# A change to a kernel

A Trainium2 kernel in raw Bass. Each change is traced through the code before it is run; then its result is given, and at the end why.

## The inputs

From the reference program:

~~~python
kernel_name = 'mk_conv_preact_d1_conv_nhwc384_r2_fe2ccc'
_drawn_inputs = setup_inputs
def setup_inputs(seed: int=0):
    np.random.seed(seed)
    _w = jnp.asarray
    def _rec_inputs():
        import jax
        import jax.numpy as jnp
        _gk = jax.random.key(seed)
        x = -0.0001204 + 0.9999 * jax.random.normal(jax.random.fold_in(_gk, 1), (8, 56, 88, 192), jnp.float32)
        return x
    x = _rec_inputs()
    def _L0_conv_setup():
        import jax, jax.numpy as jnp
        import numpy as np
        WH, WW = (7, 11)
        NUM_HEADS = 8
        key = jax.random.key(seed)
        ks = jax.random.split(key, 5)
        B, H, W, C = (8, 56, 88, 192)
        x = jax.random.normal(ks[0], (B, H, W, C), dtype=jnp.float32)
        s = 1.0 / np.sqrt(C)
        qkv_w = jax.random.normal(ks[1], (C, 3 * C), dtype=jnp.float32) * s
        qkv_b = jax.random.normal(ks[2], (3 * C,), dtype=jnp.float32) * 0.02
        proj_w = jax.random.normal(ks[3], (C, C), dtype=jnp.float32) * s
        proj_b = jax.random.normal(ks[4], (C,), dtype=jnp.float32) * 0.02
        return {'x': x, 'qkv_w': qkv_w, 'qkv_b': qkv_b, 'proj_w': proj_w, 'proj_b': proj_b}
    _L0_conv_all = _L0_conv_setup()
    _L0_conv_in = {k: v for k, v in _L0_conv_all.items() if k in ('qkv_w', 'qkv_b', 'proj_w', 'proj_b')}
    del _L0_conv_all
    return {'x': x, 'L0_conv_qkv_w': _L0_conv_in['qkv_w'], 'L0_conv_qkv_b': _L0_conv_in['qkv_b'], 'L0_conv_proj_w': _L0_conv_in['proj_w'], 'L0_conv_proj_b': _L0_conv_in['proj_b']}
def setup_inputs(seed=0):
    import zlib
    import numpy as np
    out = dict(_drawn_inputs(seed))
    spreads = {}
    factors = {'L0_conv_qkv_b': 2.72, 'L0_conv_proj_b': 2.989}
    for name, (base, spread) in spreads.items():
        noise = np.random.default_rng([zlib.crc32(name.encode()), seed]).standard_normal(out[name].shape)
        drawn = base * np.exp(spread * noise) if base else spread * noise
        out[name] = jnp.asarray(drawn.astype(out[name].dtype))
    for name, factor in factors.items():
        out[name] = (out[name] * factor).astype(out[name].dtype)
    return out
~~~

## The kernel

This version passes the check below. Parts that the changes do not touch are left out, as marked.

~~~python
import math
from contextlib import ExitStack
import concourse.bass as bass
from concourse import mybir
F32 = mybir.dt.float32
F16 = mybir.dt.float16
BF16 = mybir.dt.bfloat16
ALU = mybir.AluOpType
ACT = mybir.ActivationFunctionType
AXIS = mybir.AxisListType
RMAX = bass.bass_isa.ReduceOp.max
BATCH, HEIGHT, WIDTH, CH = 8, 56, 88, 192
WIN_H, WIN_W = 7, 11
TOK = WIN_H * WIN_W
TOKE = TOK + 1
HEADS, HD = 8, 24
GROUPS, GCH = 32, 6
EPS = 1e-5
NWC = WIDTH // WIN_W
STRIPS = 2
ROWS = STRIPS * WIN_H
PART = ROWS * NWC
BLOCKS = BATCH * HEIGHT // ROWS
BLOCKS_IMG = HEIGHT // ROWS
WINS = STRIPS * NWC
PAIRS = WINS // 2
N_PAIRS = BLOCKS * PAIRS
PAIRS_IMG = BLOCKS_IMG * PAIRS
TILES = WIN_W
COLS = WINS * TOK
CA, CB = 128, CH - 128
ROW_G, NG, NJ = 32, 4, 2
AUG = HD + 1
FULL = 128
PAD = FULL - TOK
NUM = 4 * TOK
HALF = 2 * WIN_W
N_PART = HALF * GCH // 2
SAMPLES = 4 * PART
DEN_P, DEN_F = 88, 14
STEP_TILES = [(0, 2), (2, 2), (4, 2), (6, 1), (7, 1), (8, 1), (9, 1), (10, 1)]
X_LEAD = PAIRS + 2
SPLIT_LEAD = X_LEAD + 1
NORM_LEAD = SPLIT_LEAD + 1
AV_LAG = 1
NUM_LAG = 2
BACK_LAG = 3
O_LAG = 5
P_LAG = PAIRS + O_LAG
FIRST, END = -NORM_LEAD, N_PAIRS + P_LAG
V_BUFS, NUM_BUFS, INV_BUFS = 4, 6, 4
AUG_ONE = 32768.0
MARGIN = 4.0
BIAS_ROOM = 64.0
LOG_SHIFT = math.log(64.0)
A_HI, B_HI2, A_LO, B_LO1 = range(4)
LO = CH
ONE = 2 * CH
def exists(index, limit=N_PAIRS):
    return 0 <= index < limit
def stat_groups(slot):
    out = []
    for g in range(1, BATCH):
        base = g * PAIRS_IMG
        for h, first in ((0, base - 52), (1, base - 36)):
            for n in range(GROUPS):
                at = first + n // 2
                if at < FIRST:
                    at = FIRST + (2 * (at - first) + n % 2) // 4
                if at == slot:
                    out.append((g, h, n))
    return out
M1, M2, ROOT, RSTD = 20, 18, 16, 15
def image_at(slot, lead):
    g, r = divmod(slot + lead, PAIRS_IMG)
    return g if r == 0 and 1 <= g < BATCH else None
def window_attention(nc, x, qkv_w, qkv_b, proj_w, proj_b, out):
    x_rows = x.rearrange("b (s r) (w c) d -> (b s) (r w) (c d)", r=ROWS, c=WIN_W)
    x_blk = x.rearrange("b (s r) (w c) d -> (b s) w r (c d)", r=ROWS, c=WIN_W)
    out_blk = out.rearrange("b (s r) (w c) d -> (b s) w r (c d)", r=ROWS, c=WIN_W)
    den_dram = nc.dram_tensor("den_dram", (INV_BUFS, NG, NUM), F32, kind="Internal").ap()
    with ExitStack() as ctx:
        def sb(name, shape, dt=F32):
            return ctx.enter_context(nc.sbuf_tensor(name, shape, dt))
        def sem(name):
            return ctx.enter_context(nc.semaphore(name))
# ... lines 87 to 89 left out
        ones = sb("ones", [128, 128])
# ... lines 91 to 93 left out
        W = ("hiA", "loA", "B", "Bb")
# ... lines 95 to 103 left out
        mean_all, rstd_all = sb("mean_all", [PART, BATCH * GROUPS]), sb("rstd_all", [PART, BATCH * GROUPS])
        st_sum, st_var, st_log = sb("st_sum", [PART, GROUPS]), sb("st_var", [PART, GROUPS]), sb("st_log", [PART, GROUPS])
        st_root, newton = sb("st_root", [PART, GROUPS]), sb("newton", [PART, GROUPS])
        st_dev, st_sq = sb("st_dev", [PART, 2, GROUPS, 2]), sb("st_sq", [PART, 2, GROUPS, 2])
        x_norm = [sb(f"x_norm{p}", [PART, TILES, CH]) for p in range(2)]
        x_split = [sb(f"x_split{p}", [PART, TILES, 2 * CH + CB], F16) for p in range(2)]
        y_blk = [sb(f"y_blk{p}", [PART, TILES, CH]) for p in range(2)]
        xT = [sb(f"xT{p}", [128, 4, COLS + PAD], F16) for p in range(2)]
        oT_hi = [sb(f"oT_hi{p}", [128, NJ, TILES, PART], F16) for p in range(2)]
# ... lines 113 to 115 left out
        q_hi, q_lo = sb_qk("q_hi"), sb_qk("q_lo")
        k_hi = [sb_qk(f"k_hi{p}") for p in range(2)]
        k_lo = [sb_qk(f"k_lo{p}") for p in range(2)]
        v_all = [sb(f"v_all{p}", [TOK, 2 * HEADS, ROW_G]) for p in range(V_BUFS)]
        neg_max = sb("neg_max", [TOK, 4, NG, ROW_G], BF16)
        probs = [sb(f"probs{p}", [TOK, NG, 4 * TOK]) for p in range(2)]
        num = [sb(f"num{p}", [128, NUM]) for p in range(NUM_BUFS)]
        den = [sb(f"den{p}", [DEN_P, DEN_F]) for p in range(2)]
        inv = [sb(f"inv{p}", [DEN_P, DEN_F]) for p in range(2)]
        inv_all = [sb(f"inv_all{p}", [128, NUM]) for p in range(INV_BUFS)]
        o32 = [sb(f"o32_{p}", [128, NUM]) for p in range(2)]
        ps_s = ctx.enter_context(nc.psum_tensor("ps_s", [128, NG, 512], F32))
        ps_q = ctx.enter_context(nc.psum_tensor("ps_q", [128, 512], F32))
        ps_k = ctx.enter_context(nc.psum_tensor("ps_k", [128, 512], F32))
        ps_a = ctx.enter_context(nc.psum_tensor("ps_a", [128, 512], F32))
        ps_b = ctx.enter_context(nc.psum_tensor("ps_b", [128, 512], F32))
        ps_k16 = ps_k[:, :].bitcast(F16)
        pe_scores, pe_scoresT, pe_max = sem("pe_scores"), sem("pe_scoresT"), sem("pe_max_added")
        pe_q, pe_k, pe_v = sem("pe_q"), sem("pe_k"), sem("pe_v")
        pe_av, pe_proj, pe_xT = sem("pe_av"), sem("pe_proj"), sem("pe_xT")
        act_k, act_exp, act_xT, act_v = sem("act_k"), sem("act_exp"), sem("act_xT"), sem("act_v")
        act_num, act_oT, act_x = sem("act_num"), sem("act_oT"), sem("act_x")
        dve_max, dve_q_hi, dve_q, dve_k = sem("dve_max"), sem("dve_q_hi"), sem("dve_q"), sem("dve_k")
        dve_inv, dve_out = sem("dve_inv"), sem("dve_out")
        pool_o, pool_oT, pool_x = sem("pool_o"), sem("pool_oT"), sem("pool_x")
        pool_centred, pool_norm = sem("pool_centred"), sem("pool_norm")
        dma_den = [sem(f"dma_den{p}") for p in range(2)]
        dma_inv = [sem(f"dma_inv{p}") for p in range(2)]
        dma_inv_all = [sem(f"dma_inv_all{p}") for p in range(INV_BUFS)]
        dma_x = [sem(f"dma_x{p}") for p in range(2)]
        dma_y = [sem(f"dma_y{p}") for p in range(2)]
# ... lines 147 to 150 left out
        setup_chain, stat_read, stat_dev = sem("setup_chain"), sem("stat_read"), sem("stat_dev")
        pe_mean, pe_var, stat_var, act_log, act_root = sem("pe_mean"), sem("pe_var"), sem("stat_var"), sem("act_log"), sem("act_root")
        stats_done = sem("stats_done")
        def reach(eng, semaphore, count):
            if count > 0:
                eng.wait_ge(semaphore, count)
        def parity(s):
            return (s // PAIRS) % 2
        def x_step(bufs, s):
            t0, n = STEP_TILES[s % PAIRS]
            return bufs[parity(s)][:, t0:t0 + n, :]
        def xT_tokens(buf, c):
            return xT[buf][:, :, 0:COLS].rearrange("p k (v c r) -> p k v c r", v=WINS, c=WIN_W)[:, :, :, c, :]
# ... lines 164 to 173 left out
        def heads(t):
            return t[:, 0:4 * TOKE].rearrange("p (a n) -> p a n", a=4)[:, :, 0:TOK]
        def of_image(table, g):
            return table[:, g * GROUPS:(g + 1) * GROUPS]
        block = ctx.enter_context(nc.Block())
        @block.sync
        def _(sp):
# ... lines 181 to 190 left out
            for i in range(FIRST, END):
                p = i - NUM_LAG
                if exists(p):
                    sp.wait_ge(act_num, p + 1)
                    sp.dma_start(den[p % 2][:, :], num[p % NUM_BUFS][HD:128:ROW_G, :]).then_inc(dma_den[p % 2], 16)
                b = i - BACK_LAG
                if exists(b):
                    sp.wait_ge(dma_inv[b % 2], 16 * (b // 2 + 1))
                    reach(sp, pool_o, b - INV_BUFS + 1)
                    for g in range(NG):
                        sp.dma_start(inv_all[b % INV_BUFS][ROW_G * g:ROW_G * (g + 1), :],
                                     den_dram[b % INV_BUFS, g:g + 1, :].broadcast_to([ROW_G, NUM]))\
                            .then_inc(dma_inv_all[b % INV_BUFS], 16)
                if exists(p):
                    sp.wait_ge(dve_inv, p + 1)
                    reach(sp, pool_o, p - INV_BUFS + 1)
                    sp.dma_start(den_dram[p % INV_BUFS, :, :].rearrange("g (a e) -> (g a) e", e=DEN_F), inv[p % 2][:, :])\
                        .then_inc(dma_inv[p % 2], 16)
            for p in range(2):
                sp.wait_ge(dma_out[p], 16 * (BLOCKS // 2))
        @block.gpsimd
        def _(pool):
# ... lines 213 to 217 left out
            nc.gpsimd.affine_select(out=ident[:, :], in_=ident[:, :], compare_op=ALU.not_equal, fill=1.0,
                                    base=0, pattern=[[-1, 128]], channel_multiplier=1).then_inc(pool_const, 1)
            for p in range(2):
                nc.gpsimd.memset(x_split[p][:, :, ONE:ONE + CB], 1.0)
            pool.wait_ge(weights_big, 1)
            nc.gpsimd.partition_all_reduce(big[:, :], big_own[:, :], 128, RMAX).then_inc(weights_big, 1)
            def of_group(table, g, n):
                return of_image(table, g).unsqueeze(1).unsqueeze(3).broadcast_to([PART, n, GROUPS, GCH])
            for i in range(FIRST, END):
# ... lines 227 to 229 left out
                    nc.gpsimd.tensor_tensor(o32[o % 2][:, :], num[o % NUM_BUFS][:, :], inv_all[o % INV_BUFS][:, :], ALU.mult)\
                        .then_inc(pool_o, 1)
                n = i + NORM_LEAD
                if exists(n):
                    g = n // PAIRS_IMG
                    if n % PAIRS_IMG == 0:
                        pool.wait_ge(stats_done, g + 1)
                    if n % PAIRS == 0:
                        pool.wait_ge(dma_x[parity(n)], 16 * (n // PAIRS // 2 + 1))
                    tiles = STEP_TILES[n % PAIRS][1]
                    x4 = x_step(x_norm, n).rearrange("p c (g k) -> p c g k", k=GCH)
                    nc.gpsimd.tensor_tensor(x4, x4, of_group(mean_all, g, tiles), ALU.subtract).then_inc(pool_centred, 1)
                    pool.wait_ge(pool_centred, n + 1)
                    nc.gpsimd.tensor_tensor(x4, x4, of_group(rstd_all, g, tiles), ALU.mult).then_inc(pool_norm, 1)
                x_s = i + SPLIT_LEAD
                if exists(x_s):
                    pool.wait_ge(act_x, x_s + 1)
                    xs = x_step(x_split, x_s)
                    nc.gpsimd.tensor_tensor(xs[:, :, LO:2 * CH], x_step(x_norm, x_s), xs[:, :, 0:CH], ALU.subtract)\
                        .then_inc(pool_x, 1)
                if exists(o):
                    pool.wait_ge(act_oT, o + 1)
# ... lines 252 to 254 left out
        def _(act):
# ... lines 256 to 291 left out
            for i in range(FIRST, END):
# ... lines 293 to 298 left out
                if exists(x_s):
                    act.wait_ge(pe_xT, x_s + 1)
                    t0, n = STEP_TILES[x_s % PAIRS]
                    for c in range(n):
                        last = nc.scalar.activation(xT_tokens(parity(x_s), t0 + c), xT_psum(c), ACT.Copy)
                    last.then_inc(act_xT, 1)
                k = i + 1
                if exists(k):
                    act.wait_ge(pe_k, k + 1)
                    nc.scalar.activation(heads(k_hi[k % 2]), heads(ps_k), ACT.Copy).then_inc(act_k, 1)
                x_s = i + SPLIT_LEAD
                if exists(x_s):
                    act.wait_ge(pool_norm, x_s + 1)
                    nc.scalar.activation(x_step(x_split, x_s)[:, :, 0:CH], x_step(x_norm, x_s), ACT.Copy)\
                        .then_inc(act_x, 1)
                v = i + 1
                if exists(v):
                    act.wait_ge(pe_v, v + 1)
                    nc.scalar.activation(v_all[v % V_BUFS][:, :, 0:HD],
                                         ps_a[0:TOK, 0:2 * CH].rearrange("p (h d) -> p h d", d=HD), ACT.Copy)\
                        .then_inc(act_v, 1)
                o = i - O_LAG
                if exists(o):
                    act.wait_ge(pool_o, o + 1)
                    reach(act, pe_proj, o // PAIRS * PAIRS - PAIRS)
# ... lines 324 to 349 left out
        def _(dve):
            chained = [0]
            def link(instruction):
                chained[0] += 1
                instruction.then_inc(setup_chain, 1)
                dve.wait_ge(setup_chain, chained[0])
            tt, ts, copy = nc.vector.tensor_tensor, nc.vector.tensor_scalar, nc.vector.tensor_copy
            memset = nc.vector.memset
            def group_stats(g, h, n):
                if n == 0:
                    dve.wait_ge(dma_stat[h], 2 * 16 * (g + 1))
                last = nc.vector.bn_stats(stat6[g % 2][:, h, n, :], x_stat[h][:, :, GCH * n:GCH * (n + 1)])
                if n == GROUPS - 1:
                    last.then_inc(stat_read, 1)
            def deviations(g):
                dve.wait_ge(pe_mean, g + 1)
                sums = ps_b[0:PART, 0:4 * GROUPS].rearrange("p (h g e) -> p g h e", h=2, e=2)
                link(nc.vector.tensor_reduce(st_sum[:, :], sums, AXIS.XY, ALU.add))
                mean = of_image(mean_all, g)
                link(ts(mean, st_sum[:, :], 1.0 / SAMPLES, None, ALU.mult))
                parts = stat6[g % 2][:, :, :, :].rearrange("p h g (e t) -> p h g e t", e=2)
                for h in range(2):
                    last = tt(st_dev[:, h, :, :], parts[:, h, :, :, 1], mean.unsqueeze(2).broadcast_to([PART, GROUPS, 2]),
                              ALU.subtract)
                link(last)
                link(tt(st_sq[:, :, :, :], st_dev[:, :, :, :], st_dev[:, :, :, :], ALU.mult))
                for h in range(2):
                    last = nc.vector.scalar_tensor_tensor(out=st_dev[:, h, :, :], in0=st_sq[:, h, :, :], scalar=float(N_PART),
                                                          in1=parts[:, h, :, :, 2], op0=ALU.mult, op1=ALU.add)
                last.then_inc(stat_dev, 1)
            def variance(g):
                dve.wait_ge(pe_var, g + 1)
                sums = ps_b[0:PART, 0:4 * GROUPS].rearrange("p (h g e) -> p g h e", h=2, e=2)
                link(nc.vector.tensor_reduce(st_sum[:, :], sums, AXIS.XY, ALU.add))
                ts(st_var[:, :], st_sum[:, :], 1.0 / (SAMPLES * N_PART), EPS, ALU.mult, ALU.add).then_inc(stat_var, 1)
            def newton_root(g):
                dve.wait_ge(act_root, g + 1)
                dve.wait_ge(stat_var, g + 1)
                link(tt(newton[:, :], st_root[:, :], st_root[:, :], ALU.mult))
                link(tt(newton[:, :], newton[:, :], st_var[:, :], ALU.mult))
                link(ts(newton[:, :], newton[:, :], -0.5, 1.5, ALU.mult, ALU.add))
                tt(of_image(rstd_all, g), st_root[:, :], newton[:, :], ALU.mult).then_inc(stats_done, 1)
# ... lines 392 to 416 left out
            link(nc.vector.tensor_reduce(big_own[:, :], big_parts[:, :, :], AXIS.X, ALU.max))
            link(ts(big_own[:, :], big_own[:, :], 1e-30, None, ALU.max))
            ts(big_own[:, 0:2], big_own[:, 0:2], MARGIN, None, ALU.mult).then_inc(weights_big, 1)
            for n in range(GROUPS):
                group_stats(0, 0, n)
            dve.wait_ge(weights_big, 2)
            link(nc.vector.reciprocal(scale_inv[:, :], big[:, 2:3]))
            link(ts(bp_big[:, :], bp_big[:, :], 1.0 / BIAS_ROOM, None, ALU.mult))
# ... lines 425 to 464 left out
            dve.wait_ge(pool_const, 5)
            copy(ident16[:, :], ident[:, :])
            ts(ident_aug[:, :], ident[0:TOK, 0:TOK], 1.0 / AUG_ONE, None, ALU.mult).then_inc(setup_w, 1)
            for n in range(GROUPS):
                group_stats(0, 1, n)
            deviations(0)
            variance(0)
            newton_root(0)
            for i in range(FIRST, END):
                g = image_at(i, M1 - 1)
                if g is not None:
                    deviations(g)
                g = image_at(i, M2 - 1)
                if g is not None:
                    variance(g)
                if exists(i):
                    dve.wait_ge(pe_scores, i + 1)
                    nc.vector.tensor_reduce(neg_max[:, :, :, HD:HD + 1].rearrange("p a g e -> p g (a e)"),
                                            scores(), AXIS.X, ALU.max, negate=True).then_inc(dve_max, 1)
                k = i + 1
                if exists(k):
                    dve.wait_ge(act_k, k + 1)
                    tt(heads(k_lo[k % 2]), heads(ps_k), heads(k_hi[k % 2]), ALU.subtract).then_inc(dve_k, 1)
                if exists(i):
                    dve.wait_ge(pe_max, i + 1)
                    tt(heads(q_lo), heads(ps_q), heads(q_hi), ALU.subtract).then_inc(dve_q, 1)
                p = i - NUM_LAG
                if exists(p):
                    dve.wait_ge(dma_den[p % 2], 16 * (p // 2 + 1))
                    reach(dve, dma_inv[p % 2], 16 * (p // 2))
                    nc.vector.reciprocal(inv[p % 2][:, :], den[p % 2][:, :]).then_inc(dve_inv, 1)
                for job in stat_groups(i):
                    group_stats(*job)
                q = i + 1
                if exists(q):
                    dve.wait_ge(pe_q, q + 1)
                    copy(heads(q_hi), heads(ps_q)).then_inc(dve_q_hi, 1)
                r = i - P_LAG
                if exists(r):
                    dve.wait_ge(pe_proj, r + 1)
# ... lines 505 to 507 left out
                    nc.vector.scalar_tensor_tensor(
                        out=y, in0=ps_b[0:PART, 0:STEP_TILES[r % PAIRS][1] * CH].rearrange("p (c d) -> p c d", d=CH),
                        scalar=out_scale[0:PART, :], in1=y, op0=ALU.mult, op1=ALU.add).then_inc(dve_out, 1)
                g = image_at(i, RSTD)
                if g is not None:
                    newton_root(g)
        @block.tensor
        def _(pe):
            mm = nc.tensor.matmul
            def means(g):
                pe.wait_ge(stat_read, 2 * g + 2)
                rhs = stat6[g % 2][:, :, :, :].rearrange("p h g (e t) -> p (h g e) t", e=2)[:, :, 1]
                mm(ps_b[0:PART, 0:4 * GROUPS], ones[0:PART, 0:PART], rhs, start=True, stop=True).then_inc(pe_mean, 1)
            def squares(g):
                pe.wait_ge(stat_dev, g + 1)
                mm(ps_b[0:PART, 0:4 * GROUPS], ones[0:PART, 0:PART], st_dev[:, :, :, :].rearrange("p h g e -> p (h g e)"),
                   start=True, stop=True).then_inc(pe_var, 1)
            pe.wait_ge(pool_const, 5)
            means(0)
            squares(0)
            pe.wait_ge(setup_w, 2)
            pe.wait_ge(dma_bias, 2 * 16)
            reach(pe, stat_var, 1)
# ... lines 531 to 534 left out
            PASSES = ((A_HI, "hiA"), (A_HI, "loA"), (A_LO, "hiA"), (B_HI2, "B"), (B_LO1, "Bb"))
            def qk_projection(bank, which, j, s):
                at = 2 * (s % PAIRS) * TOK
                dst = bank[:, 2 * j * TOKE:2 * (j + 1) * TOKE].rearrange("p (w n) -> p w n", w=2)[:, :, 0:TOK]
                return products(dst, [(wqk[w][:, 2 * which + j, :, :].rearrange("p g e -> p (g e)"),
                                       xT[parity(s)][:, c, at:at + 2 * TOK]) for c, w in PASSES], first=j == 0)
            def v_projection(s):
                for w in range(2):
                    at = (2 * (s % PAIRS) + w) * TOK
                    last = products(ps_a[:, w * CH:(w + 1) * CH],
                                    [(xT[parity(s)][:, c, at:at + FULL], wv[k][:, :]) for c, k in PASSES], first=w == 0)
                return last
            def project(r, c):
                t0 = STEP_TILES[r % PAIRS][0]
                hi, lo = oT_hi[parity(r)], oT_lo[parity(r)]
                passes = []
                for j in range(NJ):
                    passes += [(hi[:, j, t0 + c, :], wp_hi[:, j, :]), (hi[:, j, t0 + c, :], wp_lo[:, j, :]),
                               (lo[:, j, t0 + c, :], wp_hi[:, j, :])]
                return products(ps_b[0:PART, c * CH:(c + 1) * CH], passes, first=c == 0)
            def attention_output(s):
                for w in range(2):
                    for j in range(NJ):
                        for g in range(NG):
                            at = (2 * w + j) * TOK
                            o = ps_a[ROW_G * g:ROW_G * (g + 1), 2 * j * TOK:2 * (j + 1) * TOK]\
                                .rearrange("p (c w r) -> p c w r", c=WIN_W, w=2)[:, :, w, :]
                            last = mm(o, v_all[s % V_BUFS][:, HEADS * w + NG * j + g, :], probs[s % 2][:, g, at:at + TOK],
                                      start=True, stop=True, skip_group_check=True)
                return last
            def rows(g):
                return slice(ROW_G * g, ROW_G * g + AUG)
            def transposed_scores(s, pairs, begins):
                for k, q in pairs:
                    for w in range(2):
                        for j in range(NJ):
                            a, at = (2 * j + w) * TOKE, (2 * w + j) * TOKE
                            for g in range(NG):
                                last = mm(ps_s[:, g, at:at + TOK], k[rows(g), a:a + FULL], q[rows(g), a:a + TOK],
                                          start=begins, stop=False, skip_group_check=True)
                            begins = False
                return last
            for i in range(FIRST, END):
                r = i - P_LAG
                if exists(i):
                    pe.wait_ge(dve_q_hi, i + 1)
                    pe.wait_ge(act_k, i + 1)
                    reach(pe, act_exp, i)
                    for w in range(2):
                        for j in range(NJ):
                            a, at = (2 * j + w) * TOKE, (2 * w + j) * TOKE
                            for g in range(NG):
                                last = mm(ps_s[:, g, at:at + TOK], q_hi[rows(g), a:a + FULL],
                                          k_hi[i % 2][rows(g), a:a + TOK], start=w == 0 and j == 0, stop=True,
                                          skip_group_check=True)
                    last.then_inc(pe_scores, 1)
                k = i + 1
                if exists(k):
                    reach(pe, act_xT, min(i + X_LEAD, N_PAIRS))
                    reach(pe, dve_k, k)
                    qk_projection(ps_k, 1, 0, k)
                    qk_projection(ps_k, 1, 1, k).then_inc(pe_k, 1)
                v = i + 1
                if exists(v):
                    reach(pe, act_num, i - NUM_LAG + 1)
                    reach(pe, act_v, v)
                    v_projection(v).then_inc(pe_v, 1)
                if exists(i):
                    pe.wait_ge(dve_max, i + 1)
                    for w in range(2):
# ... lines 605 to 608 left out
                    last.then_inc(pe_max, 1)
                    pe.wait_ge(dve_k, i + 1)
                    transposed_scores(i, ((k_hi[i % 2], q_hi), (k_lo[i % 2], q_hi)), True)
                if exists(r):
                    reach(pe, dve_out, r)
                    reach(pe, pool_oT, r // PAIRS * PAIRS + PAIRS)
                    if image_at(i, M1 - 1) is not None:
                        reach(pe, stat_dev, image_at(i, M1 - 1) + 1)
                    if image_at(i, M2 - 1) is not None:
                        reach(pe, stat_var, image_at(i, M2 - 1) + 1)
                    last = project(r, 0)
                    if STEP_TILES[r % PAIRS][1] == 1:
                        last.then_inc(pe_proj, 1)
                if exists(i):
                    pe.wait_ge(dve_q, i + 1)
                    transposed_scores(i, ((k_hi[i % 2], q_lo),), False).then_inc(pe_scoresT, 1)
                if exists(r) and STEP_TILES[r % PAIRS][1] == 2:
                    project(r, 1).then_inc(pe_proj, 1)
                q = i + 1
                if exists(q):
                    reach(pe, dve_q, q)
                    qk_projection(ps_q, 0, 0, q)
                    qk_projection(ps_q, 0, 1, q).then_inc(pe_q, 1)
                a = i - AV_LAG
                if exists(a):
                    pe.wait_ge(act_exp, a + 1)
                    reach(pe, act_v, min(i + 2, N_PAIRS))
                    reach(pe, act_num, a)
                    attention_output(a).then_inc(pe_av, 1)
                x_s = i + X_LEAD
                if exists(x_s):
                    reach(pe, dve_k, i + 2)
                    reach(pe, act_xT, x_s)
                    pe.wait_ge(pool_x, x_s + 1)
                    t0, n = STEP_TILES[x_s % PAIRS]
                    for c in range(n):
                        src = x_split[parity(x_s)]
                        for chunk, rows_to, cols in ((A_HI, slice(0, 128), slice(0, CA)),
                                                     (B_HI2, slice(0, CB), slice(CA, CH)),
                                                     (B_HI2, slice(CB, 128), slice(CA, CH)),
                                                     (A_LO, slice(0, 128), slice(LO, LO + CA)),
                                                     (B_LO1, slice(0, 128), slice(LO + CA, ONE + CB))):
                            at = (4 * c + chunk) * PART
                            last = nc.tensor.transpose(ps_k16[rows_to, at:at + PART], src[:, t0 + c, cols],
                                                       ident16[0:PART, 0:PART])
                    last.then_inc(pe_xT, 1)
                g = image_at(i, M1)
                if g is not None:
                    reach(pe, dve_out, r + 1)
                    means(g)
                g = image_at(i, M2)
                if g is not None:
                    reach(pe, dve_out, r + 1)
                    squares(g)
def kernel(x, L0_conv_qkv_w, L0_conv_qkv_b, L0_conv_proj_w, L0_conv_proj_b):
    import numpy as np
    import concourse.bacc as bacc
# ... lines 666 to 669 left out
    args = [nc.dram_tensor(name, a.shape, mybir.dt.from_np(a.dtype), kind="ExternalInput").ap()
            for name, a in arrays.items()]
    out = nc.dram_tensor("out", (BATCH, HEIGHT, WIDTH, CH), F32, kind="ExternalOutput").ap()
# ... lines 673 to 676 left out
~~~

## The check

Each version is built for the chip and then run in the instruction-level simulator with its race detector on. The run must end, and the outputs must be finite and agree with the reference within bounds. A version can fail by a data race, a semaphore race, a deadlock, NaN or inf, wrong values, a read of memory that it has not written, or a refusal by the build. The simulator fills memory that was never written with NaN and refuses most reads of bytes that still belong to an earlier tile. The race detector takes semaphore waits and drains, with what follows from them, as order. Queue order serves between TensorE's matmuls and transposes, except in the row-tile case below; on another engine it does not order a compute instruction's write after an earlier compute instruction's read, whatever the distance. It also counts as data races, when nothing orders them, two engines on one PSUM bank and 32-partition quadrant, reads included; two matmuls from different row tiles of one tiling mode into one bank and quadrant; and two Pool instructions in which different Q7 cores both read or both write the same 16 partitions, the cores being counted from each operand's start partition. A wait on an engine's compute instruction covers its earlier compute instructions. Most reads of SBUF or PSUM bytes last written under another tensor's name are refused, padding included.

## Change 1, to the kernel above

~~~diff
--- before.py
+++ after.py
@@ -37,25 +37,26 @@
 HALF = 2 * WIN_W
 N_PART = HALF * GCH // 2
 SAMPLES = 4 * PART
-DEN_P, DEN_F = 88, 14
+DEN_P, DEN_F = 44, 28
 STEP_TILES = [(0, 2), (2, 2), (4, 2), (6, 1), (7, 1), (8, 1), (9, 1), (10, 1)]
 X_LEAD = PAIRS + 2
 SPLIT_LEAD = X_LEAD + 1
 NORM_LEAD = SPLIT_LEAD + 1
 AV_LAG = 1
 NUM_LAG = 2
-BACK_LAG = 3
-O_LAG = 5
+INV_LAG = 4
+BACK_LAG = 5
+O_LAG = 8
 P_LAG = PAIRS + O_LAG
 FIRST, END = -NORM_LEAD, N_PAIRS + P_LAG
-V_BUFS, NUM_BUFS, INV_BUFS = 4, 6, 4
+V_BUFS, NUM_BUFS, DEN_BUFS, INV_BUFS, ROW_BUFS = 4, 8, 4, 4, 8
 AUG_ONE = 32768.0
 MARGIN = 4.0
 BIAS_ROOM = 64.0
 LOG_SHIFT = math.log(64.0)
 A_HI, B_HI2, A_LO, B_LO1 = range(4)
-LO = CH
-ONE = 2 * CH
+STAT = 512 - 4 * GROUPS
+HI2, LO, ONE = CH, CH + CB, 2 * CH + CB
 def exists(index, limit=N_PAIRS):
     return 0 <= index < limit
 def stat_groups(slot):
@@ -78,7 +79,7 @@
     x_rows = x.rearrange("b (s r) (w c) d -> (b s) (r w) (c d)", r=ROWS, c=WIN_W)
     x_blk = x.rearrange("b (s r) (w c) d -> (b s) w r (c d)", r=ROWS, c=WIN_W)
     out_blk = out.rearrange("b (s r) (w c) d -> (b s) w r (c d)", r=ROWS, c=WIN_W)
-    den_dram = nc.dram_tensor("den_dram", (INV_BUFS, NG, NUM), F32, kind="Internal").ap()
+    den_dram = nc.dram_tensor("den_dram", (ROW_BUFS, NG, NUM), F32, kind="Internal").ap()
     with ExitStack() as ctx:
         def sb(name, shape, dt=F32):
             return ctx.enter_context(nc.sbuf_tensor(name, shape, dt))
@@ -106,7 +107,7 @@
         st_root, newton = sb("st_root", [PART, GROUPS]), sb("newton", [PART, GROUPS])
         st_dev, st_sq = sb("st_dev", [PART, 2, GROUPS, 2]), sb("st_sq", [PART, 2, GROUPS, 2])
         x_norm = [sb(f"x_norm{p}", [PART, TILES, CH]) for p in range(2)]
-        x_split = [sb(f"x_split{p}", [PART, TILES, 2 * CH + CB], F16) for p in range(2)]
+        x_split = [sb(f"x_split{p}", [PART, TILES, 4 * CA], F16) for p in range(2)]
         y_blk = [sb(f"y_blk{p}", [PART, TILES, CH]) for p in range(2)]
         xT = [sb(f"xT{p}", [128, 4, COLS + PAD], F16) for p in range(2)]
         oT_hi = [sb(f"oT_hi{p}", [128, NJ, TILES, PART], F16) for p in range(2)]
@@ -120,8 +121,8 @@
         neg_max = sb("neg_max", [TOK, 4, NG, ROW_G], BF16)
         probs = [sb(f"probs{p}", [TOK, NG, 4 * TOK]) for p in range(2)]
         num = [sb(f"num{p}", [128, NUM]) for p in range(NUM_BUFS)]
-        den = [sb(f"den{p}", [DEN_P, DEN_F]) for p in range(2)]
-        inv = [sb(f"inv{p}", [DEN_P, DEN_F]) for p in range(2)]
+        den = [sb(f"den{p}", [DEN_P, DEN_F]) for p in range(DEN_BUFS)]
+        inv = [sb(f"inv{p}", [DEN_P, DEN_F]) for p in range(DEN_BUFS)]
         inv_all = [sb(f"inv_all{p}", [128, NUM]) for p in range(INV_BUFS)]
         o32 = [sb(f"o32_{p}", [128, NUM]) for p in range(2)]
         ps_s = ctx.enter_context(nc.psum_tensor("ps_s", [128, NG, 512], F32))
@@ -138,9 +139,10 @@
         dve_max, dve_q_hi, dve_q, dve_k = sem("dve_max"), sem("dve_q_hi"), sem("dve_q"), sem("dve_k")
         dve_inv, dve_out = sem("dve_inv"), sem("dve_out")
         pool_o, pool_oT, pool_x = sem("pool_o"), sem("pool_oT"), sem("pool_x")
+        dve_centred0, dve_norm0, pool_dup = sem("dve_centred0"), sem("dve_norm0"), sem("pool_dup")
         pool_centred, pool_norm = sem("pool_centred"), sem("pool_norm")
-        dma_den = [sem(f"dma_den{p}") for p in range(2)]
-        dma_inv = [sem(f"dma_inv{p}") for p in range(2)]
+        dma_den = [sem(f"dma_den{p}") for p in range(DEN_BUFS)]
+        dma_inv = [sem(f"dma_inv{p}") for p in range(DEN_BUFS)]
         dma_inv_all = [sem(f"dma_inv_all{p}") for p in range(INV_BUFS)]
         dma_x = [sem(f"dma_x{p}") for p in range(2)]
         dma_y = [sem(f"dma_y{p}") for p in range(2)]
@@ -192,20 +194,22 @@
                 p = i - NUM_LAG
                 if exists(p):
                     sp.wait_ge(act_num, p + 1)
-                    sp.dma_start(den[p % 2][:, :], num[p % NUM_BUFS][HD:128:ROW_G, :]).then_inc(dma_den[p % 2], 16)
+                    reach(sp, dve_inv, p - DEN_BUFS + 1)
+                    sp.dma_start(den[p % DEN_BUFS][:, :], num[p % NUM_BUFS][HD:128:ROW_G, :]).then_inc(dma_den[p % DEN_BUFS], 16)
                 b = i - BACK_LAG
                 if exists(b):
-                    sp.wait_ge(dma_inv[b % 2], 16 * (b // 2 + 1))
+                    sp.wait_ge(dma_inv[b % DEN_BUFS], 16 * (b // DEN_BUFS + 1))
                     reach(sp, pool_o, b - INV_BUFS + 1)
                     for g in range(NG):
                         sp.dma_start(inv_all[b % INV_BUFS][ROW_G * g:ROW_G * (g + 1), :],
-                                     den_dram[b % INV_BUFS, g:g + 1, :].broadcast_to([ROW_G, NUM]))\
+                                     den_dram[b % ROW_BUFS, g:g + 1, :].broadcast_to([ROW_G, NUM]))\
                             .then_inc(dma_inv_all[b % INV_BUFS], 16)
-                if exists(p):
-                    sp.wait_ge(dve_inv, p + 1)
-                    reach(sp, pool_o, p - INV_BUFS + 1)
-                    sp.dma_start(den_dram[p % INV_BUFS, :, :].rearrange("g (a e) -> (g a) e", e=DEN_F), inv[p % 2][:, :])\
-                        .then_inc(dma_inv[p % 2], 16)
+                d = i - INV_LAG
+                if exists(d):
+                    sp.wait_ge(dve_inv, d + 1)
+                    reach(sp, pool_o, d - ROW_BUFS + 1)
+                    sp.dma_start(den_dram[d % ROW_BUFS, :, :].rearrange("g (a e) -> (g a) e", e=DEN_F), inv[d % DEN_BUFS][:, :])\
+                        .then_inc(dma_inv[d % DEN_BUFS], 16)
             for p in range(2):
                 sp.wait_ge(dma_out[p], 16 * (BLOCKS // 2))
         @block.gpsimd
@@ -218,7 +222,7 @@
             nc.gpsimd.affine_select(out=ident[:, :], in_=ident[:, :], compare_op=ALU.not_equal, fill=1.0,
                                     base=0, pattern=[[-1, 128]], channel_multiplier=1).then_inc(pool_const, 1)
             for p in range(2):
-                nc.gpsimd.memset(x_split[p][:, :, ONE:ONE + CB], 1.0)
+                nc.gpsimd.memset(x_split[p][:, :, ONE:], 1.0)
             pool.wait_ge(weights_big, 1)
             nc.gpsimd.partition_all_reduce(big[:, :], big_own[:, :], 128, RMAX).then_inc(weights_big, 1)
             def of_group(table, g, n):
@@ -230,22 +234,23 @@
                     nc.gpsimd.tensor_tensor(o32[o % 2][:, :], num[o % NUM_BUFS][:, :], inv_all[o % INV_BUFS][:, :], ALU.mult)\
                         .then_inc(pool_o, 1)
                 n = i + NORM_LEAD
-                if exists(n):
+                if exists(n) and n >= PAIRS:
                     g = n // PAIRS_IMG
-                    if n % PAIRS_IMG == 0:
+                    if n % PAIRS_IMG == 0 or n == PAIRS:
                         pool.wait_ge(stats_done, g + 1)
                     if n % PAIRS == 0:
                         pool.wait_ge(dma_x[parity(n)], 16 * (n // PAIRS // 2 + 1))
                     tiles = STEP_TILES[n % PAIRS][1]
                     x4 = x_step(x_norm, n).rearrange("p c (g k) -> p c g k", k=GCH)
                     nc.gpsimd.tensor_tensor(x4, x4, of_group(mean_all, g, tiles), ALU.subtract).then_inc(pool_centred, 1)
-                    pool.wait_ge(pool_centred, n + 1)
+                    pool.wait_ge(pool_centred, n - PAIRS + 1)
                     nc.gpsimd.tensor_tensor(x4, x4, of_group(rstd_all, g, tiles), ALU.mult).then_inc(pool_norm, 1)
                 x_s = i + SPLIT_LEAD
                 if exists(x_s):
                     pool.wait_ge(act_x, x_s + 1)
                     xs = x_step(x_split, x_s)
-                    nc.gpsimd.tensor_tensor(xs[:, :, LO:2 * CH], x_step(x_norm, x_s), xs[:, :, 0:CH], ALU.subtract)\
+                    nc.gpsimd.tensor_copy(xs[:, :, HI2:LO], xs[:, :, CA:CH])
+                    nc.gpsimd.tensor_tensor(xs[:, :, LO:ONE], x_step(x_norm, x_s), xs[:, :, 0:CH], ALU.subtract)\
                         .then_inc(pool_x, 1)
                 if exists(o):
                     pool.wait_ge(act_oT, o + 1)
@@ -302,13 +307,12 @@
                     for c in range(n):
                         last = nc.scalar.activation(xT_tokens(parity(x_s), t0 + c), xT_psum(c), ACT.Copy)
                     last.then_inc(act_xT, 1)
-                k = i + 1
-                if exists(k):
-                    act.wait_ge(pe_k, k + 1)
-                    nc.scalar.activation(heads(k_hi[k % 2]), heads(ps_k), ACT.Copy).then_inc(act_k, 1)
                 x_s = i + SPLIT_LEAD
                 if exists(x_s):
-                    act.wait_ge(pool_norm, x_s + 1)
+                    if x_s < PAIRS:
+                        act.wait_ge(dve_norm0, 1)
+                    else:
+                        act.wait_ge(pool_norm, x_s - PAIRS + 1)
                     nc.scalar.activation(x_step(x_split, x_s)[:, :, 0:CH], x_step(x_norm, x_s), ACT.Copy)\
                         .then_inc(act_x, 1)
                 v = i + 1
@@ -317,6 +321,10 @@
                     nc.scalar.activation(v_all[v % V_BUFS][:, :, 0:HD],
                                          ps_a[0:TOK, 0:2 * CH].rearrange("p (h d) -> p h d", d=HD), ACT.Copy)\
                         .then_inc(act_v, 1)
+                k = i + 1
+                if exists(k):
+                    act.wait_ge(pe_k, k + 1)
+                    nc.scalar.activation(heads(k_hi[k % 2]), heads(ps_k), ACT.Copy).then_inc(act_k, 1)
                 o = i - O_LAG
                 if exists(o):
                     act.wait_ge(pool_o, o + 1)
@@ -363,7 +371,7 @@
                     last.then_inc(stat_read, 1)
             def deviations(g):
                 dve.wait_ge(pe_mean, g + 1)
-                sums = ps_b[0:PART, 0:4 * GROUPS].rearrange("p (h g e) -> p g h e", h=2, e=2)
+                sums = ps_q[0:PART, STAT:STAT + 4 * GROUPS].rearrange("p (h g e) -> p g h e", h=2, e=2)
                 link(nc.vector.tensor_reduce(st_sum[:, :], sums, AXIS.XY, ALU.add))
                 mean = of_image(mean_all, g)
                 link(ts(mean, st_sum[:, :], 1.0 / SAMPLES, None, ALU.mult))
@@ -379,7 +387,7 @@
                 last.then_inc(stat_dev, 1)
             def variance(g):
                 dve.wait_ge(pe_var, g + 1)
-                sums = ps_b[0:PART, 0:4 * GROUPS].rearrange("p (h g e) -> p g h e", h=2, e=2)
+                sums = ps_q[0:PART, STAT:STAT + 4 * GROUPS].rearrange("p (h g e) -> p g h e", h=2, e=2)
                 link(nc.vector.tensor_reduce(st_sum[:, :], sums, AXIS.XY, ALU.add))
                 ts(st_var[:, :], st_sum[:, :], 1.0 / (SAMPLES * N_PART), EPS, ALU.mult, ALU.add).then_inc(stat_var, 1)
             def newton_root(g):
@@ -417,8 +425,20 @@
             link(nc.vector.tensor_reduce(big_own[:, :], big_parts[:, :, :], AXIS.X, ALU.max))
             link(ts(big_own[:, :], big_own[:, :], 1e-30, None, ALU.max))
             ts(big_own[:, 0:2], big_own[:, 0:2], MARGIN, None, ALU.mult).then_inc(weights_big, 1)
-            for n in range(GROUPS):
-                group_stats(0, 0, n)
+            for h in range(2):
+                for n in range(GROUPS):
+                    group_stats(0, h, n)
+            deviations(0)
+            variance(0)
+            newton_root(0)
+            dve.wait_ge(dma_x[0], 16)
+            dve.wait_ge(stats_done, 1)
+            x4 = x_norm[0][:, :, :].rearrange("p c (g k) -> p c g k", k=GCH)
+            def of_group(table):
+                return of_image(table, 0).unsqueeze(1).unsqueeze(3).broadcast_to([PART, TILES, GROUPS, GCH])
+            tt(x4, x4, of_group(mean_all), ALU.subtract).then_inc(dve_centred0, 1)
+            dve.wait_ge(dve_centred0, 1)
+            tt(x4, x4, of_group(rstd_all), ALU.mult).then_inc(dve_norm0, 1)
             dve.wait_ge(weights_big, 2)
             link(nc.vector.reciprocal(scale_inv[:, :], big[:, 2:3]))
             link(ts(bp_big[:, :], bp_big[:, :], 1.0 / BIAS_ROOM, None, ALU.mult))
@@ -465,40 +485,11 @@
             dve.wait_ge(pool_const, 5)
             copy(ident16[:, :], ident[:, :])
             ts(ident_aug[:, :], ident[0:TOK, 0:TOK], 1.0 / AUG_ONE, None, ALU.mult).then_inc(setup_w, 1)
-            for n in range(GROUPS):
-                group_stats(0, 1, n)
-            deviations(0)
-            variance(0)
-            newton_root(0)
             for i in range(FIRST, END):
-                g = image_at(i, M1 - 1)
-                if g is not None:
-                    deviations(g)
-                g = image_at(i, M2 - 1)
-                if g is not None:
-                    variance(g)
                 if exists(i):
                     dve.wait_ge(pe_scores, i + 1)
                     nc.vector.tensor_reduce(neg_max[:, :, :, HD:HD + 1].rearrange("p a g e -> p g (a e)"),
                                             scores(), AXIS.X, ALU.max, negate=True).then_inc(dve_max, 1)
-                k = i + 1
-                if exists(k):
-                    dve.wait_ge(act_k, k + 1)
-                    tt(heads(k_lo[k % 2]), heads(ps_k), heads(k_hi[k % 2]), ALU.subtract).then_inc(dve_k, 1)
-                if exists(i):
-                    dve.wait_ge(pe_max, i + 1)
-                    tt(heads(q_lo), heads(ps_q), heads(q_hi), ALU.subtract).then_inc(dve_q, 1)
-                p = i - NUM_LAG
-                if exists(p):
-                    dve.wait_ge(dma_den[p % 2], 16 * (p // 2 + 1))
-                    reach(dve, dma_inv[p % 2], 16 * (p // 2))
-                    nc.vector.reciprocal(inv[p % 2][:, :], den[p % 2][:, :]).then_inc(dve_inv, 1)
-                for job in stat_groups(i):
-                    group_stats(*job)
-                q = i + 1
-                if exists(q):
-                    dve.wait_ge(pe_q, q + 1)
-                    copy(heads(q_hi), heads(ps_q)).then_inc(dve_q_hi, 1)
                 r = i - P_LAG
                 if exists(r):
                     dve.wait_ge(pe_proj, r + 1)
@@ -508,23 +499,47 @@
                     nc.vector.scalar_tensor_tensor(
                         out=y, in0=ps_b[0:PART, 0:STEP_TILES[r % PAIRS][1] * CH].rearrange("p (c d) -> p c d", d=CH),
                         scalar=out_scale[0:PART, :], in1=y, op0=ALU.mult, op1=ALU.add).then_inc(dve_out, 1)
+                if exists(i):
+                    dve.wait_ge(pe_max, i + 1)
+                    tt(heads(q_lo), heads(ps_q), heads(q_hi), ALU.subtract).then_inc(dve_q, 1)
+                k = i + 1
+                if exists(k):
+                    dve.wait_ge(act_k, k + 1)
+                    tt(heads(k_lo[k % 2]), heads(ps_k), heads(k_hi[k % 2]), ALU.subtract).then_inc(dve_k, 1)
+                d = i - INV_LAG
+                if exists(d):
+                    dve.wait_ge(dma_den[d % DEN_BUFS], 16 * (d // DEN_BUFS + 1))
+                    reach(dve, dma_inv[d % DEN_BUFS], 16 * (d // DEN_BUFS))
+                    nc.vector.reciprocal(inv[d % DEN_BUFS][:, :], den[d % DEN_BUFS][:, :]).then_inc(dve_inv, 1)
+                for job in stat_groups(i):
+                    group_stats(*job)
+                q = i + 1
+                if exists(q):
+                    dve.wait_ge(pe_q, q + 1)
+                    copy(heads(q_hi), heads(ps_q)).then_inc(dve_q_hi, 1)
+                g = image_at(i, M1)
+                if g is not None:
+                    deviations(g)
+                g = image_at(i, M2)
+                if g is not None:
+                    variance(g)
                 g = image_at(i, RSTD)
                 if g is not None:
                     newton_root(g)
         @block.tensor
         def _(pe):
             mm = nc.tensor.matmul
-            def means(g):
+            def means(g, begins=False):
                 pe.wait_ge(stat_read, 2 * g + 2)
                 rhs = stat6[g % 2][:, :, :, :].rearrange("p h g (e t) -> p (h g e) t", e=2)[:, :, 1]
-                mm(ps_b[0:PART, 0:4 * GROUPS], ones[0:PART, 0:PART], rhs, start=True, stop=True).then_inc(pe_mean, 1)
-            def squares(g):
+                mm(ps_q[0:PART, STAT:STAT + 4 * GROUPS], ones[0:PART, 0:PART], rhs, start=begins, stop=True, skip_group_check=True).then_inc(pe_mean, 1)
+            def squares(g, begins=False):
                 pe.wait_ge(stat_dev, g + 1)
-                mm(ps_b[0:PART, 0:4 * GROUPS], ones[0:PART, 0:PART], st_dev[:, :, :, :].rearrange("p h g e -> p (h g e)"),
-                   start=True, stop=True).then_inc(pe_var, 1)
+                mm(ps_q[0:PART, STAT:STAT + 4 * GROUPS], ones[0:PART, 0:PART], st_dev[:, :, :, :].rearrange("p h g e -> p (h g e)"),
+                   start=begins, stop=True, skip_group_check=True).then_inc(pe_var, 1)
             pe.wait_ge(pool_const, 5)
-            means(0)
-            squares(0)
+            means(0, True)
+            squares(0, True)
             pe.wait_ge(setup_w, 2)
             pe.wait_ge(dma_bias, 2 * 16)
             reach(pe, stat_var, 1)
@@ -552,15 +567,14 @@
                     passes += [(hi[:, j, t0 + c, :], wp_hi[:, j, :]), (hi[:, j, t0 + c, :], wp_lo[:, j, :]),
                                (lo[:, j, t0 + c, :], wp_hi[:, j, :])]
                 return products(ps_b[0:PART, c * CH:(c + 1) * CH], passes, first=c == 0)
-            def attention_output(s):
-                for w in range(2):
-                    for j in range(NJ):
-                        for g in range(NG):
-                            at = (2 * w + j) * TOK
-                            o = ps_a[ROW_G * g:ROW_G * (g + 1), 2 * j * TOK:2 * (j + 1) * TOK]\
-                                .rearrange("p (c w r) -> p c w r", c=WIN_W, w=2)[:, :, w, :]
-                            last = mm(o, v_all[s % V_BUFS][:, HEADS * w + NG * j + g, :], probs[s % 2][:, g, at:at + TOK],
-                                      start=True, stop=True, skip_group_check=True)
+            def attention_output(s, w):
+                for j in range(NJ):
+                    for g in range(NG):
+                        at = (2 * w + j) * TOK
+                        o = ps_a[ROW_G * g:ROW_G * (g + 1), 2 * j * TOK:2 * (j + 1) * TOK]\
+                            .rearrange("p (c w r) -> p c w r", c=WIN_W, w=2)[:, :, w, :]
+                        last = mm(o, v_all[s % V_BUFS][:, HEADS * w + NG * j + g, :], probs[s % 2][:, g, at:at + TOK],
+                                  start=True, stop=True, skip_group_check=True)
                 return last
             def rows(g):
                 return slice(ROW_G * g, ROW_G * g + AUG)
@@ -575,7 +589,6 @@
                             begins = False
                 return last
             for i in range(FIRST, END):
-                r = i - P_LAG
                 if exists(i):
                     pe.wait_ge(dve_q_hi, i + 1)
                     pe.wait_ge(act_k, i + 1)
@@ -588,17 +601,26 @@
                                           k_hi[i % 2][rows(g), a:a + TOK], start=w == 0 and j == 0, stop=True,
                                           skip_group_check=True)
                     last.then_inc(pe_scores, 1)
+                r = i - P_LAG
+                if exists(r):
+                    reach(pe, dve_out, r)
+                    if r % PAIRS == 0:
+                        pe.wait_ge(pool_oT, r + PAIRS)
+                    for c in range(STEP_TILES[r % PAIRS][1]):
+                        last = project(r, c)
+                    last.then_inc(pe_proj, 1)
+                v = i + 1
+                if exists(v):
+                    reach(pe, act_xT, min(v // PAIRS * PAIRS + PAIRS, N_PAIRS))
+                    reach(pe, act_num, i - NUM_LAG + 1)
+                    reach(pe, act_v, v)
+                    v_projection(v).then_inc(pe_v, 1)
                 k = i + 1
                 if exists(k):
-                    reach(pe, act_xT, min(i + X_LEAD, N_PAIRS))
+                    pe.wait_ge(act_xT, min(i + X_LEAD, N_PAIRS))
                     reach(pe, dve_k, k)
                     qk_projection(ps_k, 1, 0, k)
                     qk_projection(ps_k, 1, 1, k).then_inc(pe_k, 1)
-                v = i + 1
-                if exists(v):
-                    reach(pe, act_num, i - NUM_LAG + 1)
-                    reach(pe, act_v, v)
-                    v_projection(v).then_inc(pe_v, 1)
                 if exists(i):
                     pe.wait_ge(dve_max, i + 1)
                     for w in range(2):
@@ -609,32 +631,24 @@
                     last.then_inc(pe_max, 1)
                     pe.wait_ge(dve_k, i + 1)
                     transposed_scores(i, ((k_hi[i % 2], q_hi), (k_lo[i % 2], q_hi)), True)
-                if exists(r):
-                    reach(pe, dve_out, r)
-                    reach(pe, pool_oT, r // PAIRS * PAIRS + PAIRS)
-                    if image_at(i, M1 - 1) is not None:
-                        reach(pe, stat_dev, image_at(i, M1 - 1) + 1)
-                    if image_at(i, M2 - 1) is not None:
-                        reach(pe, stat_var, image_at(i, M2 - 1) + 1)
-                    last = project(r, 0)
-                    if STEP_TILES[r % PAIRS][1] == 1:
-                        last.then_inc(pe_proj, 1)
+                a = i - AV_LAG
+                if exists(a):
+                    pe.wait_ge(act_exp, a + 1)
+                    pe.wait_ge(act_v, min(i + 2, N_PAIRS))
+                    reach(pe, act_num, a)
+                    attention_output(a, 0)
                 if exists(i):
                     pe.wait_ge(dve_q, i + 1)
                     transposed_scores(i, ((k_hi[i % 2], q_lo),), False).then_inc(pe_scoresT, 1)
-                if exists(r) and STEP_TILES[r % PAIRS][1] == 2:
-                    project(r, 1).then_inc(pe_proj, 1)
                 q = i + 1
                 if exists(q):
                     reach(pe, dve_q, q)
                     qk_projection(ps_q, 0, 0, q)
+                    if image_at(i, M1) is not None:
+                        means(image_at(i, M1))
+                    if image_at(i, M2) is not None:
+                        squares(image_at(i, M2))
                     qk_projection(ps_q, 0, 1, q).then_inc(pe_q, 1)
-                a = i - AV_LAG
-                if exists(a):
-                    pe.wait_ge(act_exp, a + 1)
-                    reach(pe, act_v, min(i + 2, N_PAIRS))
-                    reach(pe, act_num, a)
-                    attention_output(a).then_inc(pe_av, 1)
                 x_s = i + X_LEAD
                 if exists(x_s):
                     reach(pe, dve_k, i + 2)
@@ -642,24 +656,14 @@
                     pe.wait_ge(pool_x, x_s + 1)
                     t0, n = STEP_TILES[x_s % PAIRS]
                     for c in range(n):
-                        src = x_split[parity(x_s)]
-                        for chunk, rows_to, cols in ((A_HI, slice(0, 128), slice(0, CA)),
-                                                     (B_HI2, slice(0, CB), slice(CA, CH)),
-                                                     (B_HI2, slice(CB, 128), slice(CA, CH)),
-                                                     (A_LO, slice(0, 128), slice(LO, LO + CA)),
-                                                     (B_LO1, slice(0, 128), slice(LO + CA, ONE + CB))):
+                        for chunk in range(4):
                             at = (4 * c + chunk) * PART
-                            last = nc.tensor.transpose(ps_k16[rows_to, at:at + PART], src[:, t0 + c, cols],
+                            last = nc.tensor.transpose(ps_k16[:, at:at + PART],
+                                                       x_split[parity(x_s)][:, t0 + c, chunk * CA:(chunk + 1) * CA],
                                                        ident16[0:PART, 0:PART])
                     last.then_inc(pe_xT, 1)
-                g = image_at(i, M1)
-                if g is not None:
-                    reach(pe, dve_out, r + 1)
-                    means(g)
-                g = image_at(i, M2)
-                if g is not None:
-                    reach(pe, dve_out, r + 1)
-                    squares(g)
+                if exists(a):
+                    attention_output(a, 1).then_inc(pe_av, 1)
 def kernel(x, L0_conv_qkv_w, L0_conv_qkv_b, L0_conv_proj_w, L0_conv_proj_b):
     import numpy as np
     import concourse.bacc as bacc
~~~

### Trace

1. Hunks in order.
- Constants: DEN 44x28, INV_LAG 4, BACK_LAG 5, O_LAG 8 (P_LAG 16), NUM_BUFS 8, DEN_BUFS 4, ROW_BUFS 8, STAT = 512-128 = 384, new x_split columns.
- `den_dram`, `x_split`, `den`, `inv`: sizes. Semaphores: `dma_den`, `dma_inv` by 4; new `dve_centred0`, `dve_norm0`, `pool_dup`.
- SP: `dma_inv` store moved to INV_LAG.
- Pool: memset range moved, block 0 normalization dropped, a `tensor_copy` added.
- ACT: split waits changed; `k_hi` copy moved after `v`.
- DVE: statistics read `ps_q`; image 0 statistics and block 0 normalization in setup; loop reordered.
- PE: statistics in `ps_q` without start in the loop; project and v earlier, attention output split in two, four full transposes.

2. Denominator shapes. `num[...][HD:128:ROW_G, :]` is 4x308 = 1232 elements, and 44x28 = 1232. 308/28 = 11, so `(g a)` is 44. Closed.

3. Denominator rings. SP trip i loads p=i-2 into `den[p%4]` after `dve_inv` p-3, so reciprocal p-4 has read the slot. DVE trip i handles d=i-4, waiting `16*(d//4+1)`; for d=4 that is 32 on slot 0, and `dma_inv[0]` must be 16, so the store of d=0 has left `inv[0]`. SP stores d at trip d+4 and waits for it as b at trip d+5. The next increment of that semaphore is at d+8, so no wait mixes two DMAs. `den_dram[d%8]` is rewritten after `pool_o` d-7, meaning o=d-8 consumed its broadcast. `inv_all[b%4]` waits `pool_o` b-3. Pool needs o=i-8, whose broadcast SP issued in trip i-3. All waits point to earlier trips; at p=0 `reach` skips negative counts. The last d, 255, falls in trip 259, below END = 272. Closed.

4. `num` with eight slots: the ACT write is left out, but o32 of o=p-8 is reached through den DMA, `dve_inv`, `dma_inv`, broadcast and `pool_o`, and ACT waits `pool_o` o+1 for o=i-8 each trip.

5. x_split layout. ACT writes 0:192, Pool copies 128:192 to 192:256, the difference goes to 256:448, ones fill 448:512. The four 128-column chunks are A hi, B hi twice, A lo, B lo with ones: the same rows as the five old transposes. The PSUM end is (4*1+3+1)*112 = 896 of 1024 halves, and 112 is even, so the paired two-byte transpose writes in the Trainium skill's PSUM page land properly. Does PE see the copy? It precedes the subtraction that increments `pool_x`, which covers it. Its read follows `act_x`. Both Pool operands start at partition 0. `pool_dup` has no user. Closed.

6. Block 0 normalization. DVE waits `dma_x[0]` 16 and `stats_done` 1, subtracts, waits `dve_centred0`, multiplies and increments `dve_norm0`. ACT for x_s 0..7 waits that; for x_s=8 it waits `pool_norm` 1, from Pool n=8, whose own wait is `n - PAIRS + 1` = 1. Pool n=8 waits `stats_done` 1 and `dma_x[1]` 16; n=16 waits `dma_x[0]` 32. Counts agree. The operands have three free dims, matching the 3-D tensor_tensor patterns, and start in one quadrant.

7. Setup cycle? DVE increments `weights_big` before the statistics, so Pool proceeds. PE needs `pool_const` 5, whose printed last increment precedes Pool's wait, then runs `means(0, True)`; `squares` waits `stat_dev`, after the DVE read. `newton_root(0)` waits `act_root` 1 before the weight preparation. ACT setup lines are left out, so whether ACT first waits for DVE weights cannot be seen. A residual risk, not a finding.

8. Does statistics in `ps_q` keep values? Heads use columns 0..311; statistics use 384..511. At i=32g-20 and 32g-18, `means` and `squares` run between `qk_projection(ps_q, 0, 0, q)` and the j=1 call. The weights rearrange to 128 output rows; first=True on j=0 clears the bank on all quadrants (the inside of products is left out). By the Trainium skill's PSUM page the statistics matmul then finds clear bits at 384..511 and overwrites. j=1 carries no first, and j=0's bits stay set. In setup start=True serves. Closed.

9. Bank conflict in `ps_q`? PE rewrites it after `dve_q` i+1. DVE reads q_hi after `pe_q`, which follows `means`, then runs `deviations`. The next possible PE access is in trip i+1, the block ending in `pe_max`, behind `dve_max` i+2, whose DVE instruction follows `deviations`. The same holds for `variance`. Setup is guarded by `reach(pe, stat_var, 1)`. Statistics order: h=1 groups end at slot base-21, so `stat_read` 2g+2 stands by base-20. Root is consumed at base-15 and Pool needs it at base-12. Closed.

10. PE/ACT/DVE loop order. PE trip i: scores, project, v, k, max, av w0, scoresT, q, transposes, av w1. ACT: xT, split, v, k. DVE: max, y, q_lo, k_lo, reciprocal, q_hi. v precedes k on both PE and ACT. q_lo waits `pe_max`, which needs only `dve_max`; k_lo waits `act_k`; transposes need `dve_k` i+2 after both. av w0 needs `act_v` i+2, from PE's earlier v. Split x_s=i+11 needs normalization from Pool trip i-1. First trip i=-1: v needs `act_xT` 8, k needs 9. Among the strictest is v=8 (i=7): 16, below k's 17. No cycle in printed lines.

11. `ps_a`: v writes after `act_num` i-1, so av(i-2) is evacuated; av w0 waits `act_v`; w1 follows with only other banks between. Each av matmul starts and stops alone, on interleaved columns, so cleared bits lose nothing. The variable `a` is set after the score loops and is not reassigned in the printed lines before w1. exp(i+1) writes `probs` only after trip i+1's `pe_scoresT`, past w1 of i-1.

12. `ps_k`, `k_hi`, `k_lo`, xT reuse: `pe_k` follows PE's old reads and `dve_k`; the transposes' `pe_xT` follows the v, k and q reads of that trip. xT block b+2 begins at ACT trip 8b+7, on a transpose from trip 8b+6 after s=8b+7 was projected. Closed.

13. Project. At r%8=0, `pool_oT` r+8 covers all eight steps; o=r+7 falls in Pool trip r+15, before PE trip r+16. ACT reuse waits `pe_proj` 8B-8, met in trip 8B+7, before o=8B at trip 8B+8. `ps_b` is guarded by `dve_out` r and `pe_proj`, and statistics no longer use it. Closed.

14. Space grows by 2816 (x_split) + 2464 (num) + 672 (den, inv) bytes per partition; the total cannot be formed.

15. No printed fault is found. The riskiest access is the unstarted statistics matmul in `ps_q`, closed by the j=0 clear and the `dve_max` wait. Unseen ACT setup order and space leave a modest doubt. The forecast is a pass.

Verdict before the run: it passes the check (chance of passing: 80 in 100).

### Result

The version passed the check. It also gave the right result on a Trainium2 chip.

## Why change 1 passed

A near version failed with a data race:

~~~text
PsumBankConflict: PSUM bank conflict (core 0): DVE READ(ps_q) and the earlier PE WRITE(ps_q) both use PSUM bank 4, partitions 0-31, and nothing orders them: the earlier instruction is PE instruction #1615 and engine DVE is only synchronized with PE instructions through #1614.
Prior Instruction I-16471 :  PE Matmult wait:S[stat_read]>=4 out=[dt.float32@ps_q_set+384:[[512, 112], [1, 128]]] in=[dt.float32@stat6_1_set+1:[[384, 112], [3, 128]], dt.float32@ones_set:[[128, 112], [1, 112]]] start_tensor_calc=False stop_tensor_calc=True tile_size=(128, 128) tile_position=(0, 0)  update:S[pe_mean]++1
[cut]
~~~

From that version to this one:

~~~diff
--- before.py
+++ after.py
@@ -645,11 +645,9 @@
                     reach(pe, dve_q, q)
                     qk_projection(ps_q, 0, 0, q)
+                    if image_at(i, M1) is not None:
+                        means(image_at(i, M1))
+                    if image_at(i, M2) is not None:
+                        squares(image_at(i, M2))
                     qk_projection(ps_q, 0, 1, q).then_inc(pe_q, 1)
-                g = image_at(i, M1)
-                if g is not None:
-                    means(g)
-                g = image_at(i, M2)
-                if g is not None:
-                    squares(g)
                 x_s = i + X_LEAD
                 if exists(x_s):
~~~

The statistics matmuls now share `ps_q` with the live q projection, and the version holds because their placement keeps them ordered with DVE. `means` and `squares` stand between `qk_projection(ps_q, 0, 0, q)` and `qk_projection(ps_q, 0, 1, q).then_inc(pe_q, 1)`. DVE waits `pe_q` before `copy(heads(q_hi), heads(ps_q))`. By the check's rule a wait on a compute instruction covers its engine's earlier compute instructions, so that wait covers the statistics write too.

The near version issued `means` after the instruction that increments `pe_q`. Its message names a PE matmul into `ps_q` from column 384 with `stat_read` >= 4, so g = 1, which is trip 12. That is PE #1615, and DVE was synchronized only through #1614, likely the last matmul of the q projection. The DVE read is likely the `q_hi` copy; the message does not name it. Columns 0..311 and 384..511 are disjoint, but the check and the PSUM page of the Trainium skill count bank and quadrant, not address.

The values survive as well: the j=0 projection, passed `first=j == 0`, should clear the bank's bits, so the unstarted statistics matmul overwrites. The inside of `products` is not printed. After `pe_q`, the next PE write to `ps_q` waits behind trip i+1's `dve_max`, whose instruction follows `deviations` or `variance` on DVE.

The trace in hindsight. The forecast was right. Step 9 decided it: `pe_q` "follows `means`", the order missing from the near version; step 15 credits only the j=0 clear and `dve_max`. Step 3 is false in "All waits point to earlier trips": SP's `dve_inv` wait for d = i-4 is met by the reciprocal of the same trip i. No cycle follows, since that reciprocal needs a load from trip i-2. Step 9 says "DVE reads q_hi"; the copy reads `ps_q` and writes `q_hi`. Step 10 is loose in saying that `pe_max` "needs only `dve_max`": PE issues in order, so it also stands behind the waits of the projections before it in the trip; of those, the DVE counts `dve_out` r and `dve_k` i+1 come from trip i-1, so no cycle follows. Step 11's claim about exp waiting for `pe_scoresT`, step 12's ACT trip 8b+7, and parts of steps 4 and 8 rest on left-out lines. The pass settles the doubts over setup order in step 7 and space in step 14.

To carry over. When a matmul is moved into a PSUM bank and quadrant that another engine reads, check for each such read that semaphore waits or drains, with what follows from them, order the two, even if the columns are disjoint: for example, the matmul is, or is issued before, the compute instruction whose semaphore that read waits on, or it is issued behind a wait that covers the read; then check which start clears the bank's bits.
